# A change to a kernel

A Trainium2 kernel in raw Bass. Each change is traced through the code before it is run; then its result is given, and at the end why.

## The inputs

The reference program's inputs, by name, type and shape:

~~~text
x: float32 [4, 512, 128]
cond_1024: float32 [4, 128]
ctx_1024: float32 [4, 77, 128]
mask_BxS2_bf1: bool [4, 77]
mask_SxS_bk0: bool [512, 512]
L0_xcond_adaLN_W: float32 [128, 1152]
L0_xcond_adaLN_b: float32 [1152]
L0_xcond_norm1_w: float32 [128]
L0_xcond_qkv_W: float32 [128, 384]
L0_xcond_attn_out_W: float32 [128, 128]
L0_xcond_normc_w: float32 [128]
L0_xcond_cq_W: float32 [128, 128]
L0_xcond_ck_W: float32 [128, 128]
L0_xcond_cv_W: float32 [128, 128]
L0_xcond_co_W: float32 [128, 128]
L0_xcond_norm2_w: float32 [128]
L0_xcond_mlp_W1: float32 [128, 512]
L0_xcond_mlp_b1: float32 [512]
L0_xcond_mlp_W2: float32 [512, 128]
L0_xcond_mlp_b2: float32 [128]
L1_xcond_w_ada: float32 [128, 1152]
L1_xcond_b_ada: float32 [1152]
L1_xcond_w_qkv: float32 [128, 384]
L1_xcond_b_qkv: float32 [384]
L1_xcond_w_so: float32 [128, 128]
L1_xcond_b_so: float32 [128]
L1_xcond_w_q: float32 [128, 128]
L1_xcond_b_q: float32 [128]
L1_xcond_w_kv: float32 [128, 256]
L1_xcond_b_kv: float32 [256]
L1_xcond_w_co: float32 [128, 128]
L1_xcond_b_co: float32 [128]
L1_xcond_w_m1: float32 [128, 1024]
L1_xcond_b_m1: float32 [1024]
L1_xcond_w_m2: float32 [512, 128]
L1_xcond_b_m2: float32 [128]
L2_xcond_Wq: float32 [128, 128]
L2_xcond_bq: float32 [128]
L2_xcond_Wkv: float32 [128, 256]
L2_xcond_bkv: float32 [256]
L2_xcond_Wp: float32 [128, 128]
L2_xcond_bp: float32 [128]
L2_xcond_Wss_q: float32 [128, 256]
L2_xcond_bss_q: float32 [256]
L2_xcond_Wss_kv: float32 [128, 256]
L2_xcond_bss_kv: float32 [256]
L3_xcond_ada_w: float32 [128, 768]
L3_xcond_ada_b: float32 [768]
L3_xcond_qkv_w: float32 [128, 384]
L3_xcond_qkv_b: float32 [384]
L3_xcond_self_o_w: float32 [128, 128]
L3_xcond_self_o_b: float32 [128]
L3_xcond_norm2_g: float32 [128]
L3_xcond_norm2_b: float32 [128]
L3_xcond_q_w: float32 [128, 128]
L3_xcond_q_b: float32 [128]
L3_xcond_kv_w: float32 [128, 256]
L3_xcond_kv_b: float32 [256]
L3_xcond_cross_o_w: float32 [128, 128]
L3_xcond_cross_o_b: float32 [128]
L3_xcond_mlp_w1: float32 [128, 512]
L3_xcond_mlp_b1: float32 [512]
L3_xcond_mlp_w2: float32 [512, 128]
L3_xcond_mlp_b2: float32 [128]
~~~

## The kernel

This version passes the check below. Parts that the changes do not touch are left out, as marked.

~~~python
import numpy as np
import concourse.bass as bass
from concourse import mybir
from contextlib import ExitStack
f32, bf16, u8 = mybir.dt.float32, mybir.dt.bfloat16, mybir.dt.uint8
ALU, ACT, AX = mybir.AluOpType, mybir.ActivationFunctionType, mybir.AxisListType
B, L, C, H, D, LC = 4, 512, 128, 16, 8, 77
PT = 128
NT = L // PT
G = 4
ITEMS = B * (H // G)
COMBOS = 6
KR = D * COMBOS
MASK0 = KR
MAX0, MAXES = 64, 3 * 4
SCALE = float(np.float32(1.0) / np.sqrt(np.float32(D)))
NEG = -float(2 ** 100)
LOW = -3.0e38
SHIFT = 32
WIN = 64
ADA = [("L0_xcond_adaLN_W", 9), ("L1_xcond_w_ada", 9), ("L2_xcond_Wss_q", 2), ("L2_xcond_Wss_kv", 2),
       ("L3_xcond_ada_w", 6)]
WTS = [("L0_xcond_qkv_W", 3), ("L0_xcond_attn_out_W", 1), ("L0_xcond_cq_W", 1), ("L0_xcond_ck_W", 1),
# ... lines 24 to 29 left out
VECS = [("L0_xcond_adaLN_b", 9), ("L0_xcond_norm1_w", 1), ("L0_xcond_normc_w", 1), ("L0_xcond_norm2_w", 1),
# ... lines 31 to 35 left out
GATES = [("L0_xcond_adaLN_b", 2), ("L0_xcond_adaLN_b", 5), ("L0_xcond_adaLN_b", 8), ("L1_xcond_b_ada", 2),
         ("L1_xcond_b_ada", 5), ("L1_xcond_b_ada", 8), ("L3_xcond_ada_b", 2), ("L3_xcond_ada_b", 5)]
ROWS = [("L0_xcond_mlp_b2", 0), ("L1_xcond_b_qkv", 2), ("L1_xcond_b_so", 0), ("L1_xcond_b_kv", 1),
# ... lines 39 to 41 left out
def starts(table):
    at, n = {}, 0
    for name, k in table:
        at[name] = n
        n += k
    return at, n
ADA_AT, N_ADA = starts(ADA)
WTS_AT, N_WTS = starts(WTS)
VEC_AT, N_VEC = starts(VECS)
N_W0 = WTS_AT["L1_xcond_w_qkv"]
PHASES = [
    dict(ln=0, proj=("L0_xcond_qkv_W", None), kv=True, att=0, rope=True),
    dict(ln=1, post=("L0_xcond_attn_out_W", None, 0), proj=("L0_xcond_cq_W", None), att=1),
    dict(ln=2, post=("L0_xcond_co_W", None, 1),
         mlp=("L0_xcond_mlp_W1", "L0_xcond_mlp_b1", "L0_xcond_mlp_W2", "L0_xcond_mlp_b2", 2, False)),
    dict(ln=3, proj=("L1_xcond_w_qkv", "L1_xcond_b_qkv"), kv=True, att=2, roll=True),
    dict(ln=4, post=("L1_xcond_w_so", "L1_xcond_b_so", 3), proj=("L1_xcond_w_q", "L1_xcond_b_q"), att=3),
    dict(ln=5, post=("L1_xcond_w_co", "L1_xcond_b_co", 4),
         mlp=("L1_xcond_w_m1", "L1_xcond_b_m1", "L1_xcond_w_m2", "L1_xcond_b_m2", 5, True)),
    dict(ln=6, proj=("L2_xcond_Wq", "L2_xcond_bq"), att=4),
    dict(ln=7, post=("L2_xcond_Wp", "L2_xcond_bp", None), proj=("L3_xcond_qkv_w", "L3_xcond_qkv_b"), kv=True,
         att=5),
    dict(ln=8, post=("L3_xcond_self_o_w", "L3_xcond_self_o_b", 6), proj=("L3_xcond_q_w", "L3_xcond_q_b"),
         att=6),
    dict(ln=9, post=("L3_xcond_cross_o_w", "L3_xcond_cross_o_b", None),
         mlp=("L3_xcond_mlp_w1", "L3_xcond_mlp_b1", "L3_xcond_mlp_w2", "L3_xcond_mlp_b2", 7, False)),
]
EPS = [1e-5, 1e-5, 1e-5, 1e-6, 1e-6, 1e-6, 1e-5, 1e-6, 1e-6, 1e-6]
LN_KV = 10
SELF, WINDOW, CROSS = "self", "window", "cross"
ATTS = [dict(kind=SELF, mask=True), dict(kind=CROSS, kc=0, mask=True), dict(kind=WINDOW),
        dict(kind=CROSS, kc=1, topk=True), dict(kind=CROSS, kc=2), dict(kind=SELF), dict(kind=CROSS, kc=3)]
CONTEXT = [("L0_xcond_ck_W", 0, "L0_xcond_cv_W", 0, None, None),
# ... lines 75 to 77 left out
BIAS = 64
# ... lines 79 to 95 left out
def with_(key):
    return [p for p, ph in enumerate(PHASES) if ph.get(key)]
STEP = {"ln": list(range(len(PHASES))), "post": with_("post"), "q": with_("proj"), "kv": with_("kv"),
        "mlp": with_("mlp")}
def nth(step, p, s):
    return B * STEP[step].index(p) + s + 1
def mlp_chunks(p):
    return 2 * NT if PHASES[p]["mlp"][5] else NT
def nth_chunk(p, s, c):
    return sum(B * mlp_chunks(x) for x in STEP["mlp"] if x < p) + s * mlp_chunks(p) + c + 1
def joined(p):
    if not PHASES[p].get("post"):
        return 0
    return 2 if ATTS[PHASES[p - 1]["att"]]["kind"] == SELF else 1
def parts_written(p, s):
    return sum(16 * (6 if PHASES[x].get("kv") else 3) for x in STEP["q"] if x <= p)
def build(nc, x, ctx_in, mask_kv, mask_ss, ada, wts, vecs, bias_rows, rope, ident_in, side_in, out):
    stack = ExitStack()
    with stack:
        def sb(name, shape, dt=f32):
            return stack.enter_context(nc.sbuf_tensor(name, shape, dt))
        def sem(name):
            return stack.enter_context(nc.semaphore(name))
        q_scr = nc.dram_tensor("q_scr", (B, C, COMBOS, L), bf16, kind="Internal").ap()
        k_scr = nc.dram_tensor("k_scr", (B, C, COMBOS, L), bf16, kind="Internal").ap()
        c_scr = nc.dram_tensor("c_scr", (len(CONTEXT), C, COMBOS, B * LC), bf16, kind="Internal").ap()
# ... lines 122 to 124 left out
        X = sb("X", [PT, B, NT, C])
        W = sb("W", [C, N_WTS, C])
        COL = sb("COL", [C, N_VEC])
        BROW = sb("BROW", [1, len(ROWS), C])
        ONES = sb("ONES", [PT, PT])
        GCOL = sb("GCOL", [C, len(GATES), B])
        GATE = sb("GATE", [PT, len(GATES), B, C])
        SCSH = sb("SCSH", [C, 2, 11, B])
        IDF = sb("IDF", [PT, PT])
        IDB = sb("IDB", [PT, PT], bf16)
        IDNEG = sb("IDNEG", [PT, PT], bf16)
        SIDE = sb("SIDE", [4, L], bf16)
        SELM = sb("SELM", [PT, G, PT], bf16)
        MROW = sb("MROW", [2, B, LC], bf16)
        WROT = sb("WROT", [C, 2, C])
        QS = sb("QS", [PT, 4, G, L], bf16)
        KS = sb("KS", [PT, 4, G, L], bf16)
        ZERO = sb("ZERO", [MAXES, L], bf16)
        P = sb("P", [PT, 2, G, L])
        UT = P
        V = sb("V", [PT, B, NT, H, D + 1])
        VC = sb("VC", [LC, len(CONTEXT), B, H, D + 1])
        VG = sb("VG", [PT, 4, NT, G, 32])
        OTS = sb("OTS", [PT, 2, L])
        ON = sb("ON", [PT, B, NT, C])
        SHARE = sb("SHARE", [PT, 6144], bf16)
        COS = SHARE[:, 0:1024].bitcast(f32)
        SIN = SHARE[:, 1024:2048].bitcast(f32)
        MASKN = SHARE[:, 2048:4096].rearrange("p (t k) -> p t k", t=NT)
        MASKT = SHARE[:, 4096:6144].rearrange("p (t k) -> p t k", t=NT)
        REST = SHARE[:, 0:4 * NT * G * LC].rearrange("p (u t h k) -> p u t h k", u=4, t=NT, h=G)
        XN = sb("XN", [PT, 2, NT, C])
        HT = sb("HT", [C, 2, L + SHIFT])
        OT_ = sb("OT_", [C, 2, L])
        TMP = sb("TMP", [PT, NT, C])
        RA = sb("RA", [C, 2, L])
        PARTS = sb("PARTS", [C, 2, 2, 3, L], bf16)
        V8 = sb("V8", [PT, 4, NT, G, 8])
        V8B = sb("V8B", [PT, 2, G, 8])
        TK = sb("TK", [PT, NT, G, LC])
        JUNK = sb("JUNK", [PT, 2, L], bf16)
        MRES = sb("MRES", [PT, 2, NT, G])
        MP = sb("MP", [PT, 4, NT, G, 3], bf16)
        MTS = sb("MTS", [PT, 4, L], bf16)
        OWN = MTS[0:MAXES, :, :].rearrange("p a b -> p (a b)")
        RC = sb("RC", [PT, 2, NT, G])
        STAT = sb("STAT", [PT, NT, 6])
        MV = sb("MV", [PT, NT, 2])
        VE = sb("VE", [PT, NT])
        RSTD = sb("RSTD", [PT, 3, NT])
        HALF = sb("HALF", [PT, NT])
        COND = sb("COND", [C, 3, B])
        PF = P[:, :, :, :].rearrange("p a b c -> p (a b c)")
        ADAW = PF[:, 0:N_WTS * 0 + 28 * C].rearrange("p (n c) -> p n c", c=C)
        CTX = OTS[0:LC, 0, :].rearrange("p (b c) -> p b c", b=B)
        CTN = OTS[0:LC, 1, :].rearrange("p (b c) -> p b c", b=B)
        TKF = TK[:, :, :, :].rearrange("p a b c -> p (a b c)")
        CXT, CZT, CREST = (TKF[:, i * B * LC:(i + 1) * B * LC] for i in range(3))
        DIAG = ON[:, 0:2, :, :]
        VROW = XN[:, 0, 0, :]
        MSKU = ON[:, 2, :, :].rearrange("p a b -> p (a b)").bitcast(u8).rearrange("p (t k) -> p t k", t=NT)
        MKU = TKF[0:2, 3 * B * LC:4 * B * LC].bitcast(u8)[:, 0:B * LC]
        SIDE32 = PF[0:4, 28 * C:28 * C + L]
        CPARTS = [t.rearrange("p a b -> p (a b)").bitcast(bf16)[:, 0:3 * B * LC].rearrange("p (s k) -> p s k", s=3)
                  for t in (JUNK[:, :, :], ON[:, 3, :, :])]
        bank = [stack.enter_context(nc.psum_tensor(f"bank{i}", [PT, 512], f32)) for i in range(2)]
        ST = [stack.enter_context(nc.psum_tensor(f"scoresT{i}", [PT, 2, 512], f32)) for i in range(2)]
        b6 = stack.enter_context(nc.psum_tensor("bank6", [PT, 512], f32))
        b7 = stack.enter_context(nc.psum_tensor("bank7", [PT, 512], f32))
# ... lines 194 to 201 left out
        dve_step, pool_step = sem("dve_step"), sem("pool_step")
        on_turned, ot_ready, out_done, post_added = (sem(n) for n in ("on_turned", "ot_ready", "out_done", "post_added"))
        stats_ready, rstd_ready, xn_ready, xn_turned, h_ready = (
            sem(n) for n in ("stats_ready", "rstd_ready", "xn_ready", "xn_turned", "h_ready"))
        proj_q, proj_k, proj_v, v_ready = (sem(n) for n in ("proj_q", "proj_k", "proj_v", "v_ready"))
        q_roped = sem("q_roped")
# ... lines 208 to 225 left out
        def wt(name, chunk=0):
            return W[:, WTS_AT[name] + chunk, :]
        def col(name, chunk=0):
            i = VEC_AT[name] + chunk
            return COL[:, i:i + 1]
        def brow(name, chunk=0):
            return BROW[0:1, ROWS.index((name, chunk)), :]
        def w_ready(eng, name):
            eng.wait_ge(ld_w0 if WTS_AT[name] < N_W0 else ld_w1, 16)
        def items(eng, body):
            with eng.Fori(0, B - 1) as it:
                for u in range(G):
                    body(it, u, False)
            for u in range(G):
                body(B - 1, u, True)
# ... lines 241 to 260 left out
        def att_of(p):
            return PHASES[p - 1].get("att") if p else None
        block = stack.enter_context(nc.Block())
        @block.sync
        def _(sp):
# ... lines 266 to 280 left out
            RUNS = {0: [(0, 3, None), (3, 2, None), (5, 1, None)],
                    1: [(0, 3, 0), (3, 2, 1), (5, 1, 2)]}
            def write_parts(dst, parts, side, done):
                for first, n, one in RUNS[side]:
                    src = parts[:, 0:n] if one is None else parts[:, one:one + 1].broadcast_to(
                        [C, n] + list(parts.shape[2:]))
                    sp.dma_start(dst[:, first:first + n], src).then_inc(done, 16)
            def context_parts(l):
                sp.wait_ge(set_dve, DVE[f"part3_{l}"])
                for first, n, one in RUNS[1]:
                    sp.dma_start(c_scr[l, :, first:first + n, :],
                                 CPARTS[l % 2][:, one:one + 1].broadcast_to([C, n, B * LC])
                                 ).then_inc(ctx_k_dma[l], 16)
            def phase(p):
                ph = PHASES[p]
                if not ph.get("proj"):
                    return
                for s in range(B):
                    if s == B - 1:
                        first_loads(ATTS[ph["att"]], p)
                    for side in range(2 if ph.get("kv") else 1):
                        sp.wait_ge(part3[side], nth("kv" if side else "q", p, s))
                        write_parts((k_scr if side else q_scr)[s], PARTS[:, s % 2, side], side, scratch_written[s])
                    if p == 0 and s:
                        context_parts(s - 1)
# ... lines 306 to 339 left out
            def attention(a, p):
                for s in range(1, B):
                    sp.wait_ge(scratch_written[s], parts_written(p, s))
                ahead = a["LA"] - 1
                def max_to_q(it, u):
                    it, u = (it, u) if u < G else (it + 1, u - G)
                    sp.wait_ge(max_copied, it * G + (a["item0"] + u + 1))
                    sp.dma_start(QS[MAX0:MAX0 + MAXES, u, :, :],
                                 MTS[0:MAXES, u:u + 1, :].broadcast_to([MAXES, G, L])).then_inc(max_rows[u], 16)
                def step(it, u, last):
                    more = not (last and u + ahead >= G)
                    if a["kind"] == SELF and more:
                        max_to_q(it, u + ahead)
                    if not last:
                        sp.wait_ge(t_scored, it * (2 * G * a["KT"]) + (a["t0"] + 2 * a["KT"] * (u + 1)))
                        load(a, it + 1, u)
                if a["kind"] == SELF:
                    max_to_q(0, 0)
                if a["k"] == 0:
                    context_parts(3)
                items(sp, step)
# ... lines 361 to 370 left out
        def _(pe):
# ... lines 372 to 376 left out
            def modulation(first, chunks):
                for n in chunks:
                    raw = n < ADA_AT["L1_xcond_w_ada"]
                    mm = pe.matmul(bk[0 if first else 1][:, n * B:n * B + B], ADAW[:, n, :],
                                   COND[:, 0 if raw else 2, :], start=True, stop=True)
                mm.then_inc(set_pe, 1)
            modulation(True, range(2))
            def gate(n):
                pe.wait_ge(set_dve, DVE[f"diag{n}"])
                pe.matmul(bk[n % 2], ONES[:, :], DIAG[:, n % 2, :, :].rearrange("p a b -> p (a b)"),
                          start=True, stop=True).then_inc(set_pe, 1)
# ... lines 388 to 396 left out
            def turn_context(src):
                for b in range(B):
                    mm = pe.transpose(bk[0][:, b * LC:b * LC + LC], src[:, b, :], IDF[0:LC, 0:LC])
                mm.then_inc(set_pe, 1)
# ... lines 401 to 412 left out
            def free(dve_step, act_step):
                if dve_step:
                    pe.wait_ge(set_dve, DVE[dve_step])
                if act_step:
                    pe.wait_ge(set_act, ACTS[act_step])
            def extra(s):
                if s == 1:
                    pe.wait_ge(consts, CONSTS["ONES"])
                    modulation(False, range(2, N_ADA))
                elif s == 2:
                    pe.wait_ge(ld_ctx, 16)
                    free("scales", None)
                    turn_context(CTX)
                    context(0)
                    free("rest_0", "v_0")
                    gate(0)
                    gate(1)
                elif s == 3:
                    pe.wait_ge(ld_brow, 16)
                    free("rest_0", "gate1")
                    turn_masks()
                    free(None, "mask3")
                    gate(2)
                    gate(3)
                    free(None, "gate3")
                    context(1)
                elif s == 4:
                    free("rest_1", "v_1")
                    gate(4)
                    gate(5)
                    free("ctxn", "gate5")
                    turn_context(CTN)
                    context(2)
                elif s == 5:
                    free("rest_2", "v_2")
                    gate(6)
                    gate(7)
                    free(None, "gate7")
                    context(3)
            def entry(p):
                k = att_of(p)
                if k is not None:
                    att_over(pe, k, m_reduced)
# ... lines 456 to 474 left out
            def turn_xn(p, s):
                pe.wait_ge(xn_ready, nth("ln", p, s))
                if s >= 1:
                    pe.wait_ge(h_ready, nth("ln", p, s - 1))
# ... lines 479 to 482 left out
                for t in range(NT):
                    mm = pe.transpose(bk[2][:, t * PT:t * PT + PT], XN[:, s % 2, t, :], IDF[:, :])
                mm.then_inc(xn_turned, 1)
            def project(p, s):
                ph = PHASES[p]
# ... lines 488 to 550 left out
            def phase(p):
                is_mlp = "mlp" in PHASES[p]
                for s in range(B + 2):
                    joins = "post" in PHASES[p] and joined(p) <= s < B
                    if joins:
                        turn_on(p, s)
                    if s >= 2:
                        (up if is_mlp else project)(p, s - 2)
                    if joins:
                        project_out(p, s)
                    if 1 <= s <= B:
                        turn_xn(p, s - 1)
                    if s >= 2 and is_mlp:
                        down(p, s - 2)
                    if p == 0:
                        extra(s)
# ... lines 567 to 662 left out
                def b7_free(it, u, maxes, outs):
                    pe.wait_ge(max_copied, it * G + (a["item0"] + u + maxes))
                    pe.wait_ge(o_normed, it * G + (a["item0"] + u + outs))
# ... lines 666 to 675 left out
                        def t(pr):
                            if kt + 1 < KT:
                                t_scores(it, u, kt + 1, pr)
                            elif left > 1:
                                t_scores(it, u + 1, 0, pr)
# ... lines 681 to 736 left out
        def _(act):
            ACT_ID, ACT_EXP = ACT.Identity, ACT.Exp
# ... lines 739 to 757 left out
            def part2_of(l):
                act.wait_ge(set_dve, DVE[f"rest_{l}"])
                act.activation(CPARTS[l % 2][:, 1], CREST, ACT.Copy).then_inc(set_act, 1)
            def gate(n):
                act.wait_ge(set_pe, PES[f"gate{n}"])
                act.activation(GATE[:, n, :, :], bk[n % 2].rearrange("p (b c) -> p b c", b=B), ACT.Copy
                               ).then_inc(set_act, 1)
            def extra(s):
                if s == 2:
                    act.wait_ge(set_pe, PES["cxt"])
                    act.activation(CXT, bk[0][:, 0:B * LC], ACT.Copy).then_inc(set_act, 1)
                    part1_and_v(0)
                    gate(0)
                    gate(1)
                elif s == 3:
                    part2_of(0)
                    for kt in range(NT):
                        act.wait_ge(set_pe, PES[f"mask{kt}"])
                        act.activation(MASKT[:, kt, :], bk[kt % 2].bitcast(bf16)[:, 0:L], ACT.Copy
                                       ).then_inc(set_act, 1)
                    gate(2)
                    gate(3)
                    part1_and_v(1)
                elif s == 4:
                    part2_of(1)
                    gate(4)
                    gate(5)
                    act.wait_ge(set_pe, PES["czt"])
                    act.wait_ge(set_dve, DVE["scales"])
                    for b in range(B):
                        i = act.activation(CZT[:, b * LC:b * LC + LC], bk[0][:, b * LC:b * LC + LC], ACT_ID,
                                           scale=SCSH[:, 0, LN_KV, b:b + 1], bias=SCSH[:, 1, LN_KV, b:b + 1])
                    i.then_inc(set_act, 1)
                    part1_and_v(2)
                elif s == 5:
                    part2_of(2)
                    gate(6)
                    gate(7)
                    part1_and_v(3)
                    part2_of(3)
            def post(p, s):
                act.wait_ge(on_turned, nth("post", p, s))
                if s >= 2:
                    act.wait_ge(out_done, nth("post", p, s - 2))
                if PHASES[p - 1].get("roll"):
                    act.activation(OT_[:, s % 2, SHIFT:L], bk[0][:, 0:L - SHIFT], ACT.Copy)
                    act.activation(OT_[:, s % 2, 0:SHIFT], bk[0][:, L - SHIFT:L], ACT.Copy).then_inc(ot_ready, 1)
                else:
                    act.activation(OT_[:, s % 2, :], bk[0], ACT.Copy).then_inc(ot_ready, 1)
            def scaled(p, s):
                ln = PHASES[p]["ln"]
                sc, sh = SCSH[:, 0, ln, s:s + 1], SCSH[:, 1, ln, s:s + 1]
                act.wait_ge(xn_turned, nth("ln", p, s))
                if p == 0:
                    act.wait_ge(set_dve, DVE["scale0"])
                if p or s >= 2:
                    h_last_read(act, *((p, s - 2) if s >= 2 else (p - 1, s + 2)))
                if PHASES[p].get("roll"):
# ... lines 816 to 851 left out
            def phase(p):
                for s in range(B + 2):
                    if "post" in PHASES[p] and joined(p) <= s < B:
                        post(p, s)
                    if s >= 2:
                        (mlp if "mlp" in PHASES[p] else first_parts)(p, s - 2)
                    if 1 <= s <= B:
                        scaled(p, s - 1)
                    if p == 0:
                        extra(s)
            def attention(a, p):
                KT, KP, LA, kind = a["KT"], a["KP"], a["LA"], a["kind"]
                act.preload_act_table(ACT_EXP)
                def exps(it, u, kt):
                    n = KT * u + kt
                    for pr in range(2):
                        act.wait_ge(t_scored, it * (2 * G * KT) + (a["t0"] + 2 * n + pr + 1))
                        act.wait_ge(pv_done, it * (G * KT) + (a["u0"] + n - 1))
                        act.activation(P[0:KP, n % 2, 2 * pr:2 * pr + 2, :], ST[pr][0:KP, :, :], ACT_EXP, scale=SCALE
                                       ).then_inc(exp_done, 1)
                def copy_max(it, u):
                    it, u = (it, u) if u < G else (it + 1, u - G)
                    act.wait_ge(max_turned, it * G + (a["item0"] + u + 1))
                    act.wait_ge(t_scored, it * (2 * G * KT) + (a["t0"] + 2 * KT * (u - 3)))
                    act.activation(MTS[0:MAXES, u, :], b7[:, :].bitcast(bf16)[0:3 * G, 0:L], ACT.Copy
                                   ).then_inc(max_copied, 1)
                def copy_out(it, u):
                    act.wait_ge(pv_done, it * (G * KT) + (a["u0"] + KT * (u + 1)))
                    act.wait_ge(o_turned, it * G + (a["item0"] + u - 1))
                    act.activation(OTS[:, u % 2, :], b6[:, :], ACT.Copy).then_inc(ot_copied, 1)
                def item(it, u, last, first=False):
                    left = G - u if last else 2 * G
                    for kt in range(KT):
                        exps(it, u, kt)
                        if kt == 0 and not first:
                            copy_out(it, u - 1)
                        if kt == (2 if first and kind == SELF else 0) and left > LA - 1:
                            copy_max(it, u + LA - 1)
                        if last and u == G - 1 and kt < joined(p + 1):
                            post(p + 1, kt)
                for u in range(LA - 1):
                    copy_max(0, u)
                for u in range(G):
                    item(0, u, False, first=(u == 0))
                with act.Fori(1, B - 1) as it:
                    for u in range(G):
                        item(it, u, False)
                for u in range(G):
                    item(B - 1, u, True)
                copy_out(B - 1, G - 1)
            for p in range(len(PHASES)):
                phase(p)
                if "att" in PHASES[p]:
                    attention(ATTS[PHASES[p]["att"]], p)
        @block.vector
        def _(dve):
            steps = [0]
            def link(i):
                steps[0] += 1
                i.then_inc(dve_step, 1)
                dve.wait_ge(dve_step, steps[0])
            for s in (m_reduced, o_inverted, o_normed, top_found, top_read):
                dve.sem_inc(s, BIAS)
            cond = COL[:, VEC_AT["cond_1024"]:VEC_AT["cond_1024"] + B]
            dve.wait_ge(ld_id, 16)
            dve.tensor_copy(IDB[:, :], IDF[:, :])
            dve.tensor_scalar(IDNEG[:, :], IDF[:, :], NEG, None, ALU.mult)
            dve.wait_ge(set_act, 2)
            dve.tensor_copy(COND[:, 0, :], cond)
            link(dve.tensor_scalar(COND[:, 1, :], COND[:, 1, :], 1.0, None, ALU.add))
            link(dve.reciprocal(COND[:, 1, :], COND[:, 1, :]))
            dve.tensor_tensor(COND[:, 2, :], cond, COND[:, 1, :], ALU.mult).then_inc(set_dve, 1)
            mod0, mod = (bk[i][:, 0:128].rearrange("p (n b) -> p n b", b=B) for i in range(2))
            def put(kind, ln, ada_name, chunk, bias_name, plus=0.0):
                src = mod0 if ada_name == "L0_xcond_adaLN_W" and chunk < 2 else mod
                return dve.tensor_scalar(SCSH[:, kind, ln, :], src[:, ADA_AT[ada_name] + chunk, :],
                                         col(bias_name, chunk), plus, ALU.add, ALU.add)
            def layer0_scale(j, w):
                put(1, j, "L0_xcond_adaLN_W", 3 * j, "L0_xcond_adaLN_b")
                link(put(0, j, "L0_xcond_adaLN_W", 3 * j + 1, "L0_xcond_adaLN_b", 1.0))
                return dve.tensor_scalar(SCSH[:, 0, j, :], SCSH[:, 0, j, :], col(w), None, ALU.mult)
            def scales():
                dve.wait_ge(set_pe, PES["mod"])
                for n, (bias_name, chunk) in enumerate(GATES):
                    ada_name = {"L0_xcond_adaLN_b": "L0_xcond_adaLN_W", "L1_xcond_b_ada": "L1_xcond_w_ada",
                                "L3_xcond_ada_b": "L3_xcond_ada_w"}[bias_name]
                    dve.tensor_scalar(GCOL[:, n, :], mod[:, ADA_AT[ada_name] + chunk, :], col(bias_name, chunk),
                                      None, ALU.add)
                for j, w in enumerate(("L0_xcond_normc_w", "L0_xcond_norm2_w")):
                    layer0_scale(1 + j, w)
                for j in range(3):
                    put(1, 3 + j, "L1_xcond_w_ada", 3 * j, "L1_xcond_b_ada")
                    put(0, 3 + j, "L1_xcond_w_ada", 3 * j + 1, "L1_xcond_b_ada", 1.0)
                for ln, ada_name, bias_name in ((6, "L2_xcond_Wss_q", "L2_xcond_bss_q"),
                                                (LN_KV, "L2_xcond_Wss_kv", "L2_xcond_bss_kv")):
                    put(0, ln, ada_name, 0, bias_name, 1.0)
                    put(1, ln, ada_name, 1, bias_name)
                for ln, chunk in ((7, 0), (9, 3)):
                    put(1, ln, "L3_xcond_ada_w", chunk, "L3_xcond_ada_b")
                    put(0, ln, "L3_xcond_ada_w", chunk + 1, "L3_xcond_ada_b", 1.0)
                dve.tensor_copy(SCSH[:, 0, 8, :], col("L3_xcond_norm2_g").broadcast_to([C, B]))
                dve.tensor_copy(SCSH[:, 1, 8, :], col("L3_xcond_norm2_b").broadcast_to([C, B])
                                ).then_inc(set_dve, 1)
                dve.wait_ge(set_dve, DVE["scales"])
            def diag(n):
                if n >= 2:
                    dve.wait_ge(set_pe, PES[f"gate{n - 2}"])
                dve.tensor_tensor(DIAG[:, n % 2, :, :], IDF[:, None, :].broadcast_to([C, B, C]),
                                  GCOL[:, n, :][:, :, None].broadcast_to([C, B, C]), ALU.mult
                                  ).then_inc(set_dve, 1)
            def rotated_weights():
                dve.wait_ge(ld_w0, 16)
                for i in range(2):
                    w = wt("L0_xcond_qkv_W", i).rearrange("p (h d) -> p h d", d=D)
                    r = WROT[:, i, :].rearrange("p (h d) -> p h d", d=D)
                    dve.tensor_scalar(r[:, :, 0:D // 2], w[:, :, D // 2:D], -1.0, None, ALU.mult)
                    last = dve.tensor_copy(r[:, :, D // 2:D], w[:, :, 0:D // 2])
                last.then_inc(set_dve, 1)
            def masks():
                dve.wait_ge(ld_side, 16)
                dve.tensor_copy(SIDE[:, :], SIDE32)
                dve.wait_ge(ld_mask, 32)
                dve.tensor_scalar(MROW[:, :, :].rearrange("p b k -> p (b k)"), MKU, -NEG, NEG, ALU.mult,
                                  ALU.add)
                dve.tensor_scalar(MASKN, MSKU, -NEG, NEG, ALU.mult, ALU.add).then_inc(set_dve, 1)
            def normalise_context():
                dve.wait_ge(ld_ctx, 16)
                for b in range(B):
                    i = dve.bn_stats(STAT[0:LC, b, :], CTX[:, b, :])
                link(i)
                for b in range(B):
                    i = dve.bn_aggr(MV[0:LC, b, :], STAT[0:LC, b, :])
                i.then_inc(set_dve, 1)
                dve.wait_ge(set_dve, DVE["cstat"])
                dve.wait_ge(set_pool, 1)
                for b in range(B):
                    i = dve.tensor_scalar(CTN[:, b, :], CTX[:, b, :], MV[0:LC, b, 0:1], RSTD[0:LC, 2, b:b + 1],
                                          ALU.subtract, ALU.mult)
                i.then_inc(set_dve, 1)
                dve.wait_ge(set_dve, DVE["ctxn"])
            def rest_of(l):
                kb = CONTEXT[l][4]
                dve.wait_ge(set_act, ACTS[f"part1_{l}"])
                if kb:
                    i = dve.scalar_tensor_tensor(out=CREST, in0=bk[0][:, 0:B * LC], scalar=col(kb),
                                                 in1=CPARTS[l % 2][:, 0], op0=ALU.add, op1=ALU.subtract)
                else:
                    i = dve.tensor_tensor(CREST, bk[0][:, 0:B * LC], CPARTS[l % 2][:, 0], ALU.subtract)
                i.then_inc(set_dve, 1)
            def part3_of(l):
                dve.wait_ge(set_act, ACTS[f"part2_{l}"])
                dve.wait_ge(set_dve, DVE[f"rest_{l}"])
                dve.tensor_tensor(CPARTS[l % 2][:, 2], CREST, CPARTS[l % 2][:, 1], ALU.subtract
                                  ).then_inc(set_dve, 1)
                dve.wait_ge(set_dve, DVE[f"part3_{l}"])
            def extra(s):
                if s == 0:
                    dve.wait_ge(set_pe, PES["mod0"])
                    layer0_scale(0, "L0_xcond_norm1_w").then_inc(set_dve, 1)
                    rotated_weights()
                elif s == 1:
                    masks()
                    dve.memset(VG[:, :, :, :, :], 0.0)
                    scales()
                elif s == 2:
                    diag(0)
                    diag(1)
                    rest_of(0)
                    diag(2)
                    diag(3)
                elif s == 3:
                    part3_of(0)
                    rest_of(1)
                    normalise_context()
                    diag(4)
                    diag(5)
                elif s == 4:
                    part3_of(1)
                    rest_of(2)
                    diag(6)
                    diag(7)
                elif s == 5:
                    part3_of(2)
                    rest_of(3)
                    part3_of(3)
            def post(p, s):
                gate = PHASES[p]["post"][2]
                dve.wait_ge(out_done, nth("post", p, s))
                ps = bk[1].rearrange("p (t c) -> p t c", t=NT)
                if gate is None:
                    dve.tensor_tensor(X[:, s, :, :], ps, X[:, s, :, :], ALU.add).then_inc(post_added, 1)
                else:
                    link(dve.tensor_tensor(TMP[:, :, :], ps,
                                           GATE[:, gate, s, :][:, None, :].broadcast_to([PT, NT, C]), ALU.mult))
                    dve.tensor_tensor(X[:, s, :, :], TMP[:, :, :], X[:, s, :, :], ALU.add).then_inc(post_added, 1)
                dve.wait_ge(post_added, nth("post", p, s))
            def stats(p, s):
                if p == 0:
                    dve.wait_ge(ld_x[s], 16)
                if p or s:
                    dve.wait_ge(xn_ready, nth("ln", p, s) - 1)
                    dve.wait_ge(rstd_ready, nth("ln", p, s) - 1)
                for t in range(NT):
                    i = dve.bn_stats(STAT[:, t, :], X[:, s, t, :])
                link(i)
                for t in range(NT):
                    i = dve.bn_aggr(MV[:, t, :], STAT[:, t, :])
                i.then_inc(stats_ready, 1)
            def normalise(p, s):
                dve.wait_ge(rstd_ready, nth("ln", p, s))
                if p or s >= 2:
                    dve.wait_ge(xn_turned, nth("ln", p, s) - 2)
                dve.wait_ge(stats_ready, nth("ln", p, s))
                for t in range(NT):
                    i = dve.tensor_scalar(XN[:, s % 2, t, :], X[:, s, t, :], MV[:, t, 0:1], RSTD[:, s % 2, t:t + 1],
                                          ALU.subtract, ALU.mult)
                i.then_inc(xn_ready, 1)
            def join(p, s):
                if "post" in PHASES[p]:
                    post(p, s)
                stats(p, s)
                normalise(p, s)
            def rests(p, s):
                ph = PHASES[p]
                bias = ph["proj"][1]
                sides = range(2 if ph.get("kv") else 1)
                if ph.get("rope"):
                    dve.wait_ge(ld_rope, 16)
                    for side in sides:
                        dve.wait_ge((proj_q, proj_k)[side], s + 1)
                        if s:
                            dve.wait_ge(part3[side], s)
                        dve.tensor_tensor(RA[:, side, :], bk[5 if side else 3], COS, ALU.mult)
                        link(dve.tensor_tensor(TMP[:, :, :].rearrange("p a b -> p (a b)"), bk[6 if side else 4], SIN,
                                               ALU.mult))
                        dve.tensor_tensor(RA[:, side, :], RA[:, side, :], TMP[:, :, :].rearrange("p a b -> p (a b)"),
                                          ALU.add).then_inc(q_roped, 1)
                        dve.wait_ge(q_roped, 2 * s + side + 1)
                for side in sides:
                    n = nth("kv" if side else "q", p, s)
                    src = RA[:, side, :] if ph.get("rope") else bk[5 if side else 3]
                    dve.wait_ge(part1[side], n)
                    if n >= 2:
                        dve.wait_ge(part3[side], n - 1)
                    if bias:
                        i = dve.scalar_tensor_tensor(out=RA[:, side, :], in0=src, scalar=col(bias, side),
                                                     in1=PARTS[:, s % 2, side, 0, :], op0=ALU.add, op1=ALU.subtract)
                    else:
                        i = dve.tensor_tensor(RA[:, side, :], src, PARTS[:, s % 2, side, 0, :], ALU.subtract)
                    i.then_inc(rest1[side], 1)
                for side in sides:
                    dve.wait_ge(part2[side], nth("kv" if side else "q", p, s))
                    dve.tensor_tensor(PARTS[:, s % 2, side, 2, :], RA[:, side, :], PARTS[:, s % 2, side, 1, :],
                                      ALU.subtract).then_inc(part3[side], 1)
            def glu(p, s):
                w1, b1, _, _, gate, glu = PHASES[p]["mlp"]
                if glu:
                    for j in range(NT):
                        dve.wait_ge(act_done, ACT_FROM[p] + NT * s + j + 1)
                        dve.wait_ge(up_done, nth_chunk(p, s, 2 * j + 1))
                        dve.scalar_tensor_tensor(out=UT[:, s % 2, j, :], in0=bk[3 + (2 * j + 1) % 4],
                                                 scalar=col(b1, NT + j), in1=UT[:, s % 2, j, :], op0=ALU.add,
                                                 op1=ALU.mult).then_inc(glu_done, 1)
            def mlp_add(p, s):
                gate = PHASES[p]["mlp"][4]
                dve.wait_ge(down_done, nth("mlp", p, s))
                ps = bk[7].rearrange("p (t c) -> p t c", t=NT)
                link(dve.tensor_tensor(TMP[:, :, :], ps, GATE[:, gate, s, :][:, None, :].broadcast_to([PT, NT, C]),
                                       ALU.mult))
                dve.tensor_tensor(X[:, s, :, :], TMP[:, :, :], X[:, s, :, :], ALU.add).then_inc(mlp_added, 1)
                dve.wait_ge(mlp_added, nth("mlp", p, s))
            def phase(p):
                is_mlp = "mlp" in PHASES[p]
                for s in range(B + 2):
                    if s >= 2:
                        (glu if is_mlp else rests)(p, s - 2)
                    if joined(p) <= s < B:
                        join(p, s)
                    if s >= 2 and is_mlp:
                        mlp_add(p, s - 2)
                    if p == 0:
                        extra(s)
            def attention(a, p):
                KT, CM, kind = a["KT"], a["CM"], a["kind"]
                def reduce(it, u, c, first=False):
                    it, u = (it, u) if u < G else (it + 1, u - G)
                    if c == 0:
                        dve.wait_ge(max_split, it * G + (a["item0"] + u - 3))
                    if a.get("topk"):
                        top16(it, u, c, first)
                        return
                    dve.wait_ge(m_scored, it * (G * CM) + (a["m0"] + CM * u + c + 1))
                    ps = bank[c % 2]
                    if kind == SELF:
                        h, qt = c // NT, c % NT
                        o = V8[:, u, qt, h, 0:1]
                        if a.get("mask"):
                            dve.wait_ge(m_reduced, it * (G * CM) + (a["m0"] + CM * u + c - 1))
                            dve.sem_inc(dve_gate, 1)
                            i = dve.tensor_tensor_reduce(JUNK[:, c % 2, :], ps[:, :], MASKN[:, qt, :], 1.0, LOW,
                                                         ALU.add, ALU.max, o)
                        else:
                            i = dve.tensor_reduce(o, ps[:, :], AX.X, ALU.max)
                    elif kind == WINDOW:
                        i = dve.tensor_reduce(V8[:, u, :, c, 0], ps[:, :].rearrange("p (t k) -> p t k", t=NT), AX.X,
                                              ALU.max)
                    else:
                        i = dve.tensor_reduce(V8[:, u, c, :, 0], ps[:, :].rearrange("p (h k) -> p h k", h=G)[:, :, 0:LC],
                                              AX.X, ALU.max)
                    i.then_inc(m_reduced, 1)
                def top16(it, u, c, first):
                    ps = bank[c % 2][:, :].rearrange("p (h k) -> p h k", h=G)
                    dve.wait_ge(m_scored, it * (G * CM) + (a["m0"] + CM * u + c + 1))
                    dve.sem_inc(dve_gate, 1)
                    dve.wait_ge(rest_marked, it * (G * CM) + (BIAS + CM * u + c - 3))
                    dve.sem_inc(dve_gate, 1)
                    for h in range(G):
                        i = dve.max(V8[:, u, c, h, :], ps[:, h, 0:LC])
                    i.then_inc(top_found, 1)
                    n = CM * u + c
                    if not first:
                        dve.wait_ge(top_read, it * (G * CM) + (BIAS + n))
                        dve.sem_inc(dve_gate, 1)
                        for h in range(G):
                            i = dve.max(V8B[:, (c - 1) % 2, h, :], TK[:, (c - 1) % NT, h, :])
                        i.then_inc(top_found, 1)
                    dve.wait_ge(top_found, it * (2 * G * CM) + (BIAS + 2 * n + 1))
                    dve.sem_inc(dve_gate, 1)
                    for h in range(G):
                        i = dve.match_replace(TK[:, c, h, :], V8[:, u, c, h, :], ps[:, h, 0:LC], LOW)
                    i.then_inc(top_read, 1)
                    if first:
                        dve.sem_inc(top_found, 1)
                    else:
                        dve.wait_ge(top_found, it * (2 * G * CM) + (BIAS + 2 * n + 2))
                        dve.sem_inc(dve_gate, 1)
                        for h in range(G):
                            i = dve.match_replace(TK[:, (c - 1) % NT, h, :], V8B[:, (c - 1) % 2, h, :],
                                                  TK[:, (c - 1) % NT, h, :], LOW)
                        i.then_inc(m_reduced, 1)
                def top16_end():
                    dve.drain()
                    for h in range(G):
                        dve.max(V8B[:, (NT - 1) % 2, h, :], TK[:, NT - 1, h, :])
                    dve.drain()
                    for h in range(G):
                        i = dve.match_replace(TK[:, NT - 1, h, :], V8B[:, (NT - 1) % 2, h, :], TK[:, NT - 1, h, :], LOW)
                    i.then_inc(m_reduced, 1)
                def norm(it, u):
                    dve.wait_ge(o_turned, it * G + (a["item0"] + u + 1))
                    ps = b7[:, :].rearrange("p (t h d) -> p t h d", t=NT, h=G)
                    dve.reciprocal(RC[:, u % 2, :, :], ps[:, :, :, D]).then_inc(o_inverted, 1)
                    dve.wait_ge(o_inverted, it * G + (a["item0"] + u + 1))
                    b, g = (it, u) if u >= 0 else (it - 1, G - 1)
                    o = ON[:, bass.ds(b, 1), :, g * G * D:(g + 1) * G * D].rearrange(
                        "p o t (h d) -> p (o t) h d", d=D)
                    dve.tensor_tensor(o, ps[:, :, :, 0:D],
                                      RC[:, u % 2, :, :][:, :, :, None].broadcast_to([PT, NT, G, D]), ALU.mult
                                      ).then_inc(o_normed, 1)
                def item(it, u, last, first=False):
                    left = G - u if last else 2 * G
                    for kt in range(KT):
                        if left > a["LA"]:
                            for c in range(kt * CM // KT, (kt + 1) * CM // KT):
                                reduce(it, u + a["LA"], c)
                            if a.get("topk") and last:
                                top16_end()
                        if kt == 0 and not first:
                            norm(it, u - 1)
                if p == 0:
                    dve.wait_ge(ctx_k_dma[2], 16 * 3)
                for u in range(a["LA"]):
                    for c in range(CM):
                        reduce(0, u, c, first=(u == c == 0))
                for u in range(G):
                    item(0, u, False, first=(u == 0))
                if p == 0:
                    dve.wait_ge(ctx_k_dma[3], 16 * 3)
                with dve.Fori(1, B - 1) as it:
                    for u in range(G):
                        item(it, u, False)
                for u in range(G):
                    item(B - 1, u, True)
                for s in range(joined(p + 1)):
                    join(p + 1, s)
                norm(B - 1, G - 1)
            for p in range(len(PHASES)):
                phase(p)
                if "att" in PHASES[p]:
                    attention(ATTS[PHASES[p]["att"]], p)
        @block.gpsimd
        def _(pool):
            def fill(tile, value):
                pool.drain()
                pool.memset(tile, value).then_inc(consts, 1)
                pool.drain()
            def clear(tile):
                fill(tile.rearrange("p a b c -> p (a b c)").bitcast(f32), 0.0)
            fill(ONES[:, :], 1.0)
            fill(HALF[:, :], -0.5)
            fill(ZERO[:, :], 0.0)
            for s in (vg_ready, max_split, rest_marked):
                pool.sem_inc(s, BIAS)
            steps = [0]
            def link(i):
                steps[0] += 1
                i.then_inc(pool_step, 1)
                pool.wait_ge(pool_step, steps[0])
            def rsqrt(var, dst, tmp, half, eps):
                link(pool.tensor_scalar(tmp, var, eps, None, ALU.add))
                return pool.tensor_tensor(dst, tmp, half, ALU.pow)
            def extra(s):
                if s == 0:
                    fill(V[:, :, :, :, :], 1.0)
                    fill(VC[:, :, :, :, :], 1.0)
                elif s == 1:
                    link(pool.memset(MTS[:, :, :], 0.0))
                    for r in range(3):
                        link(pool.affine_select(out=MTS[:, :, :], in_=MTS[:, :, :], compare_op=ALU.not_equal,
                                                fill=-1.0, base=-r, pattern=[[-3, G], [0, L]],
                                                channel_multiplier=1))
                    pool.tensor_copy(SELM[:, :, :], MTS[:, :, 0:PT])
                    pool.drain().then_inc(consts, 1)
                elif s == 2:
                    clear(KS[32:64, :, :, :])
                    clear(KS[64:PT, :, :, :])
                elif s == 3:
                    pool.wait_ge(set_dve, DVE["cstat"])
                    rsqrt(MV[0:LC, :, 1], RSTD[0:LC, 2, :], VE[0:LC, :], HALF[0:LC, :], 1e-5).then_inc(set_pool, 1)
                    pool.wait_ge(set_pool, 1)
                    clear(QS[32:64, :, :, :])
                    clear(QS[64:PT, :, :, :])
            def phase(p):
                for s in range(B):
                    pool.wait_ge(stats_ready, nth("ln", p, s))
                    if p or s >= 2:
                        pool.wait_ge(xn_ready, nth("ln", p, s) - 2)
                    if p or s:
                        pool.wait_ge(rstd_ready, nth("ln", p, s) - 1)
                    rsqrt(MV[:, :, 1], RSTD[:, s % 2, :], VE[:, :], HALF[:, :], EPS[p]).then_inc(rstd_ready, 1)
                    if p == 0:
                        extra(s)
            def attention(a, p):
                KT, KP, CM, kind = a["KT"], a["KP"], a["CM"], a["kind"]
                if PHASES[p].get("kv"):
                    pool.wait_ge(v_ready, nth("kv", p, B - 1))
                else:
                    pool.wait_ge(set_act, ACTS[f"v_{a['kc']}"])
                    pool.wait_ge(pv_done, a["u0"])
                    pool.drain()
                    pool.memset(VG[64:PT, :, :, :, :], 0.0)
                    pool.drain()
                def step(it, u, last):
                    pool.wait_ge(pv_done, it * (G * KT) + (a["u0"] + KT * (u - 3)))
                    pool.sem_inc(pool_gate, 1)
                    b = bass.ds(it, 1)
                    if kind == CROSS:
                        pool.tensor_copy(VG[0:LC, u, 0, :, 0:D + 1],
                                         VC[:, a["kc"], b, u * G:u * G + G, :].rearrange("p o h d -> p (o h) d")
                                         ).then_inc(vg_ready, 1)
                    else:
                        pool.tensor_copy(VG[:, u, :, :, 0:D + 1],
                                         V[:, b, :, u * G:u * G + G, :].rearrange("p o t h d -> p (o t) h d")
                                         ).then_inc(vg_ready, 1)
                    if a.get("topk"):
                        pool.wait_ge(t_scored, it * (2 * G * KT) + (a["t0"] + 2 * KT * (u - 3)))
                        pool.sem_inc(pool_gate, 1)
                        for c in range(CM):
                            pool.wait_ge(m_reduced, it * (G * CM) + (a["m0"] + CM * u + c + 1))
                            pool.sem_inc(pool_gate, 1)
                            pool.tensor_scalar(REST[:, u, c, :, :], TK[:, c, :, :], LOW, None, ALU.is_gt
                                               ).then_inc(rest_marked, 1)
                    pool.wait_ge(m_reduced, it * (G * CM) + (a["m0"] + CM * (u + 1)))
                    pool.sem_inc(pool_gate, 1)
                    pool.wait_ge(max_turned, it * G + (a["item0"] + u - 3))
                    pool.sem_inc(pool_gate, 1)
                    mx = V8[:, u, :, :, 0]
                    pool.tensor_copy(MP[:, u, :, :, 0], mx)
                    pool.drain()
                    pool.tensor_tensor(MRES[:, 0, :, :], mx, MP[:, u, :, :, 0], ALU.subtract)
                    pool.drain()
                    pool.tensor_copy(MP[:, u, :, :, 1], MRES[:, 0, :, :])
                    pool.drain()
                    pool.tensor_tensor(MP[:, u, :, :, 2], MRES[:, 0, :, :], MP[:, u, :, :, 1], ALU.subtract
                                       ).then_inc(max_split, 1)
                with pool.Fori(0, B) as it:
                    for u in range(G):
                        step(it, u, False)
            for s in (m_scored, max_turned, t_scored, pv_done, o_turned):
                pool.sem_inc(s, BIAS)
            for p in range(len(PHASES)):
                phase(p)
                if "att" in PHASES[p]:
                    attention(ATTS[PHASES[p]["att"]], p)
def values(steps):
    return {name: i + 1 for i, name in enumerate(steps.split())}
PES = values("vectors mod0 mod cxt k_0 v_0 gate0 gate1 mask0 mask1 mask2 mask3 gate2 gate3 k_1 v_1"
             " gate4 gate5 czt k_2 v_2 gate6 gate7 k_3 v_3")
ACTS = values("col exp cxt part1_0 v_0 gate0 gate1 part2_0 mask0 mask1 mask2 mask3 gate2 gate3 part1_1 v_1"
              " part2_1 gate4 gate5 czt part1_2 v_2 part2_2 gate6 gate7 part1_3 v_3 part2_3")
DVE = values("cond scale0 rot mask scales diag0 diag1 rest_0 diag2 diag3 part3_0 rest_1 cstat ctxn diag4 diag5"
             " part3_1 rest_2 diag6 diag7 part3_2 rest_3 part3_3")
CONSTS = values("ONES HALF ZERO V VC OWN KS32 KS64 QS32 QS64")
ACT_FROM = {p: sum(B * NT for x in STEP["mlp"] if x < p) for p in STEP["mlp"]}
def prior_write(p, s):
    if s >= 2:
        return s - 2, parts_written(p, s - 2)
    i = STEP["q"].index(p)
    return (s + 2, parts_written(STEP["q"][i - 1], s + 2)) if i else None
def kernel(**inputs):
    import concourse.bacc as _bacc
    from concourse.bass_utils import run_bass_kernel_spmd as _run
    nc = _bacc.Bacc("TRN2", target_bir_lowering=False, num_devices=1)
    def chunked(name, n):
        w = np.asarray(inputs[name])
        return w.reshape(C, n, C) if w.shape[0] == C else w.reshape(n, C, C).transpose(1, 0, 2)
    def vec(name, chunk):
        return np.asarray(inputs[name]).reshape(-1, C)[chunk]
    d = D // 2
    freq = np.float32(1.0) / np.float32(10000.0) ** (np.arange(0, D, 2, dtype=np.float32) / D)
    angle = np.outer(np.arange(L // 2, dtype=np.float32), freq)
    angle = np.concatenate([angle, angle], axis=-1)
    table = [np.tile(fn(angle).astype(np.float32).T, (H, 2)) for fn in (np.cos, np.sin)]
    odd = (np.arange(L) // WIN % 2).astype(np.float32)
    arrays = {
        "x": np.asarray(inputs["x"]), "ctx": np.asarray(inputs["ctx_1024"]),
        "mask_kv": np.asarray(inputs["mask_BxS2_bf1"]), "mask_ss": np.asarray(inputs["mask_SxS_bk0"]),
        "ada": np.concatenate([chunked(*e) for e in ADA], axis=1),
        "wts": np.concatenate([chunked(*e) for e in WTS], axis=1),
        "vecs": np.concatenate([np.asarray(inputs[n]).reshape(-1, C) for n, _ in VECS], axis=0),
        "bias_rows": np.stack([vec(*e) for e in ROWS])[None],
        "rope": np.concatenate(table, axis=1),
        "ident": np.eye(PT, dtype=np.float32),
        "side": np.stack([1 - odd, odd, NEG * odd, NEG * (1 - odd)]).astype(np.float32),
    }
    arrays = {f"in_{k}": np.ascontiguousarray(v) for k, v in arrays.items()}
    args = [nc.dram_tensor(k, v.shape, mybir.dt.from_np(v.dtype), kind="ExternalInput").ap()
            for k, v in arrays.items()]
    o = nc.dram_tensor("out_0", (B, L, C), f32, kind="ExternalOutput").ap()
    build(nc, *args, o)
    return _run(nc, [arrays], core_ids=[0]).results[0]["out_0"]
~~~

## The check

Each version is built for the chip and then run in the instruction-level simulator with its race detector on. The run must end, and the outputs must be finite and agree with the reference within bounds. A version can fail by a data race, a semaphore race, a deadlock, NaN or inf, wrong values, a read of memory that it has not written, or a refusal by the build. The simulator fills memory that was never written with NaN and refuses most reads of bytes that still belong to an earlier tile. The race detector takes semaphore waits and drains, with what follows from them, as order. Queue order serves between TensorE's matmuls and transposes, except in the row-tile case below; on another engine it does not order a compute instruction's write after an earlier compute instruction's read, whatever the distance. It also counts as data races, when nothing orders them, two engines on one PSUM bank and 32-partition quadrant, reads included; two matmuls from different row tiles of one tiling mode into one bank and quadrant; and two Pool instructions in which different Q7 cores both read or both write the same 16 partitions, the cores being counted from each operand's start partition. A wait on an engine's compute instruction covers its earlier compute instructions. Most reads of SBUF or PSUM bytes last written under another tensor's name are refused, padding included.

## Change 1, to the kernel above

~~~diff
--- before.py
+++ after.py
@@ -1057,20 +1057,10 @@
                 for t in range(NT):
                     i = dve.bn_aggr(MV[:, t, :], STAT[:, t, :])
                 i.then_inc(stats_ready, 1)
-            def normalise(p, s):
-                dve.wait_ge(rstd_ready, nth("ln", p, s))
-                if p or s >= 2:
-                    dve.wait_ge(xn_turned, nth("ln", p, s) - 2)
-                dve.wait_ge(stats_ready, nth("ln", p, s))
-                for t in range(NT):
-                    i = dve.tensor_scalar(XN[:, s % 2, t, :], X[:, s, t, :], MV[:, t, 0:1], RSTD[:, s % 2, t:t + 1],
-                                          ALU.subtract, ALU.mult)
-                i.then_inc(xn_ready, 1)
             def join(p, s):
                 if "post" in PHASES[p]:
                     post(p, s)
                 stats(p, s)
-                normalise(p, s)
             def rests(p, s):
                 ph = PHASES[p]
                 bias = ph["proj"][1]
@@ -1284,11 +1274,16 @@
             def phase(p):
                 for s in range(B):
                     pool.wait_ge(stats_ready, nth("ln", p, s))
+                    if p or s:
+                        pool.wait_ge(xn_ready, nth("ln", p, s) - 1)
+                    rsqrt(MV[:, :, 1], RSTD[:, s % 2, :], VE[:, :], HALF[:, :], EPS[p]).then_inc(rstd_ready, 1)
+                    pool.wait_ge(rstd_ready, nth("ln", p, s))
                     if p or s >= 2:
-                        pool.wait_ge(xn_ready, nth("ln", p, s) - 2)
-                    if p or s:
-                        pool.wait_ge(rstd_ready, nth("ln", p, s) - 1)
-                    rsqrt(MV[:, :, 1], RSTD[:, s % 2, :], VE[:, :], HALF[:, :], EPS[p]).then_inc(rstd_ready, 1)
+                        pool.wait_ge(xn_turned, nth("ln", p, s) - 2)
+                    for t in range(NT):
+                        i = pool.tensor_scalar(XN[:, s % 2, t, :], X[:, s, t, :], MV[:, t, 0:1],
+                                               RSTD[:, s % 2, t:t + 1], ALU.subtract, ALU.mult)
+                    i.then_inc(xn_ready, 1)
                     if p == 0:
                         extra(s)
             def attention(a, p):
~~~

### Trace

1. The diff, hunk by hunk.
 - Hunk 1 deletes `normalise(p, s)` from the DVE program, with its waits on `rstd_ready`, `xn_turned` and `stats_ready`. The buffers are XN, X, MV and RSTD.
 - Still in hunk 1, `join` loses its call, so on DVE it is now `post` then `stats`.
 - Hunk 2, in Pool `phase(p)`: the wait on `xn_ready` becomes nth-1 under `if p or s`. The wait `rstd_ready` nth-1 goes. A self-wait `rstd_ready >= nth` follows `rsqrt`.
 - Hunk 2 continues: a wait on `xn_turned` nth-2 and four `pool.tensor_scalar` instructions write `XN[:, s % 2, t, :]`. The last of them increments `xn_ready`.

2. Operand legality. `pool.tensor_scalar(XN.., X.., MV[:, t, 0:1], RSTD[:, s % 2, t:t + 1], subtract, mult)` has only fp32 SBUF operands, all starting at partition 0. GpSimd cannot touch PSUM according to the Trainium skill's PSUM page, and no PSUM operand appears. Pool already runs `tensor_scalar` in `rsqrt`. Both pointer scalars are fp32. Nothing here is refused on the printed rules.

3. RSTD and VE on Pool. With p=0, s=0 there is no `xn_ready` wait; `rsqrt` writes VE, is linked, writes RSTD[:,0] and sets `rstd_ready` to 1; Pool waits for 1, and then the four instructions read RSTD[:,0]. At s=1 Pool waits `xn_ready >= 1`. That is its own last `tensor_scalar` of s=0, which covers the earlier read of VE by the `pow` instruction. At p=1, s=0, nth is 5 and the wait is for 4. The dropped `rstd_ready` wait is subsumed, since `xn_ready` follows it on the same engine. Does the RSTD[:,0] reuse at s=2 lack order? `xn_ready >= 2` covers the reads of s=0. Closed.

4. XN write against PE reads. `turn_xn` reads `XN[:, s % 2, t, :]` and increments `xn_turned` once per s. At p=0, s=2 Pool waits `xn_turned >= 1`, which is the transpose of s=0 in the same slot. At p=1, s=0 (nth 5) it waits for 3, the transpose of (0,2), again slot 0. The first use of slot 0 overlaps `VROW = XN[:, 0, 0, :]`. DVE waits `set_act >= 2`, past step "col", before anything in `phase(0)`. `stats_ready` 1 follows that, and Pool waits for it. What is printed of that chain orders the new write behind the "col" step.

5. X, now read by Pool and written by DVE. RAW: `stats_ready` is incremented after `post` or the earlier `mlp_add` on DVE, and the ld_x wait is also on DVE ahead of it. WAR in an mlp phase, p=2: at s=2 `mlp_add(2, 0)` writes X[:,0] after `stats(2, 1)` has waited `xn_ready >= nth("ln", 2, 1) - 1`, the Pool read of item 0. `mlp_add(2, 2)` at s=4 follows `stats(2, 3)`, which waited for item 2. `mlp_add(2, 3)` has no later stats in the phase. It waits `down_done` for item 3, though, and PE reached that after `turn_xn(2, 3)` with `pe.wait_ge(xn_ready, ...)`. For `post(p, s)`, `out_done` comes from PE after it passed `xn_ready` of phase p-1. X is ordered by these waits.

6. MV inside the regular stream. `stats(p, s)` waits `xn_ready >= nth - 1` and `rstd_ready >= nth - 1` before `bn_stats` and `bn_aggr`. At p=0, s=1 these are 1 and 1, so Pool's reads of MV for s=0 are complete. At p=0, s=3 they are 3 and 3. At p=1, s=0 they are 4 and 4. The stream from `stats` to `stats` is ordered.

7. Who else writes MV? `normalise_context` on DVE does: `dve.bn_aggr(MV[0:LC, b, :], STAT[0:LC, b, :])` for b = 0 to 3, called from DVE `extra(3)`. The DVE order at p=0, s=3 is now `rests(0, 1)`, then `join(0, 3)` which is `stats(0, 3)` giving `stats_ready` 4, then `part3_of(0)`, `rest_of(1)`, `normalise_context()`. In the earlier code `normalise(0, 3)` stood between, with `dve.wait_ge(rstd_ready, 4)` and DVE's own reads of MV, covered by the later `link`. Both went with hunk 1.

8. Pool meanwhile, on `stats_ready >= 4`, runs `rsqrt(MV[:, :, 1], ...)` for s=3 and then four reads of `MV[:, t, 0:1]`. The overlap with the context's `bn_aggr` is partitions 0 to 76, all four t, both columns. Question: does any wait on DVE between `stats_ready` 4 and that `bn_aggr` imply `xn_ready` 4 or `rstd_ready` 4?
 - `part3_of(0)`: `set_act` part2_0, which ACT issues first in its `extra(3)`, and DVE's own `set_dve`.
 - `rest_of(1)`: `set_act` part1_1, at the end of ACT `extra(3)`. ACT reached it after `scaled(0, 2)`, hence `xn_turned >= 3`, which implies `xn_ready` 3.
 - Masks, gates 2 and 3 and `context(1)` come from PE `extra(3)`, after `turn_xn(0, 2)`. PE takes `turn_xn(0, 3)` only at s=4.
 - `normalise_context`: `ld_ctx`, a DMA load, and `link` on `dve_step`, DVE's own.
 None of these needs item 3 of Pool.

9. Could a left-out line supply the order? `context`, `part1_and_v`, `turn_masks`, `first_parts` and `project` are left out. Those calls precede PE's `turn_xn(0, 3)`. Pool's `consts` increments before s=3 end with KS64, in Pool `extra(2)`. QS32 and QS64 come after `set_dve` cstat, so waiting for them there would close a cycle. The next `dve.wait_ge(set_pool, 1)` would order Pool, but it stands after the `bn_aggr`. No printed wait orders the write after the reads.

10. Does timing hide it? DVE waits for context work before the write, so Pool may well be finished in practice. Between DVE and Pool the race detector takes only waits and drains, with what follows from them, as order, and the Trainium skill's overview calls unsynced concurrent access to one memory a real hazard. The pair stays unordered on every schedule.

11. Remaining places. Pool Q7 pairs: the memsets starting at partition 32 or 64 sit inside `fill` or the VG clear, with a drain before and after each, so the new instructions starting at partition 0 are separated from them. Progress: Pool's `xn_turned` 1 and 2 depend on `turn_xn(0, 0)` and `turn_xn(0, 1)`, which need only `xn_ready` 1 and 2 from this stream. At the end of attention, `stats(p + 1, 1)` waits for `xn_ready` of (p+1, 0). Pool gives that after its last `step`, whose printed waits do not include DVE's final `norm`. No cycle appears.

12. Weighing. XN, X, RSTD and the ordinary MV reuse are ordered. The reads of MV by Pool for (0, 3), in both `rsqrt` and the moved normalisation, have no order against `normalise_context`'s `bn_aggr` on DVE. This occurs in phase 0, on every schedule. The forecast is a data race on MV; wrong values would only be its possible consequence.

Verdict before the run: it fails with a data race (chance of passing: 5 in 100).

### Result

The version failed with a data race.

~~~text
RaceCondition: Single-core race (core 0)
WRITE(MV) without proper synchronization with prior op READ(MV) which is Pool instruction #36, but this WRITE is only synchronized with Pool instructions through #33.
Prior Instruction I-17369 :  PL TensorScalarPtr wait:S[xn_ready]>=3 out=[dt.float32@VE_set:[[4, 128], [1, 4]]] in=[dt.float32@MV_set+1:[[8, 128], [2, 4]], 0.00001] op0=AluOpType.add reverse0=False op1=AluOpType.bypass reverse1=False apply_transpose=False is_tensor_scalar_addr=False is_scalar_tensor_tensor=False is_tensor_tensor_scan=False negate_second_output=False  update:S[pool_step]++1
Current Instruction I-12263 : DVE BNStatsAggregate wait:S[dve_step]>=14 out=[dt.float32@MV_set:[[8, 77], [1, 2]]] in=[dt.float32@STAT_set:[[24, 77], [1, 6]]] 
~~~

## Trying a fix

Steps 7 to 9 found this: the DVE write is `normalise_context`'s 77-partition `bn_aggr` after `dve_step` 14; Pool #36, waiting `xn_ready` 3, is item 3's `rsqrt` read. DVE knows Pool only through #33. The repair tried here makes DVE wait for `xn_ready` 4, covering both that read and the normalisation.

~~~diff
--- before.py
+++ after.py
@@ -980,4 +980,5 @@
                     i = dve.bn_stats(STAT[0:LC, b, :], CTX[:, b, :])
                 link(i)
+                dve.wait_ge(xn_ready, nth("ln", 0, B - 1))
                 for b in range(B):
                     i = dve.bn_aggr(MV[0:LC, b, :], STAT[0:LC, b, :])
~~~

The wait for `xn_ready` 4 puts the context's `bn_aggr` after every Pool read of MV for item 3. Pool needs only `stats_ready` 4, already given by DVE, and `xn_turned` 2 before it, and it waits for `cstat` only afterwards in `extra(3)`, so no cycle closes. Later MV writes follow `set_pool` 1 or `xn_ready`. The remaining risk is a second race in aliases or left-out lines that relied on waits removed from DVE. Chance of passing: 87 in 100.

The patched version passed the check.

The run confirms that the wait for `xn_ready` 4 orders the context's `bn_aggr` after item 3's reads of MV, that it closes no cycle, and that no second race was hidden; the patched version was not run on a chip. It cures the fault and keeps the move to Pool. It gives up the overlap of that `bn_aggr`, and of the DVE work behind it, with Pool's item 3.

## Why change 1 failed

The rule is the check's: across engines, only waits and drains, with what follows from them, order a write after an earlier read. In the passing kernel, `normalise(0, 3)` waited for `rstd_ready` 4 on DVE. That covered Pool's read of MV, and DVE's own reads were covered by the later `link`. On a chip nothing holds the write back either, so item 3's normalisation could be corrupted; not run.

The trace in hindsight. Steps 7 and 8 decided it: they found the second writer of MV and tested the waits between `stats_ready` 4 and that write. Step 9 argued past the left-out `context`, `part1_and_v` and `turn_masks` by program position, and the message, which shows DVE's order with Pool ending before item 3's first read, supports it. Step 10's remark that Pool may be finished in practice is a guess that no run shows. The patched version differs from the failing one by a single wait and passed, so in the simulator the orders on X, XN and RSTD from steps 3 to 5 hold, as does step 11's finding that no cycle appears.

To carry over. When a block is moved to another engine, list every later writer of its scratch buffers, one-off set-up code included, and check that some wait or drain, or what follows from one, still orders each of those writes after the reads that stayed and the reads that moved.
